# A change to a kernel

A Trainium2 kernel in Tile for eight cores. Each change is traced through the code before it is run; then its result is given, and at the end why.

## The inputs

From the reference program:

~~~python
kernel_name = 'mk_hybrid_d1_jaxref_r8_e79665'
~~~

The reference program's inputs, by name, type and shape, before any split over the cores:

~~~text
L0_attn_a_x: bfloat16 [8, 512, 128]
L0_attn_a_Wq: bfloat16 [128, 128]
L0_attn_a_bq: bfloat16 [128]
L0_attn_a_Wk: bfloat16 [128, 128]
L0_attn_a_bk: bfloat16 [128]
L0_attn_a_Wv: bfloat16 [128, 128]
L0_attn_a_bv: bfloat16 [128]
L0_attn_a_Wo: bfloat16 [128, 128]
L0_attn_a_bo: bfloat16 [128]
L0_attn_a_alpha: bfloat16 [16, 5]
L0_attn_a_phi: bfloat16 [16, 5]
L0_attn_a_temperature: bfloat16 [1]
L0_attn_a_gamma: bfloat16 [128]
L0_attn_a_beta: bfloat16 [128]
L0_attn_b_Wq: bfloat16 [128, 128]
L0_attn_b_bq: bfloat16 [128]
L0_attn_b_Wk: bfloat16 [128, 128]
L0_attn_b_bk: bfloat16 [128]
L0_attn_b_Wv: bfloat16 [128, 128]
L0_attn_b_bv: bfloat16 [128]
L0_attn_b_dist_emb: bfloat16 [511, 8]
L0_ffn_W_router: bfloat16 [128, 8]
L0_ffn_W_up: bfloat16 [8, 128, 512]
L0_ffn_W_down: bfloat16 [8, 512, 128]
L0_ffn_W_sh_up: bfloat16 [128, 512]
L0_ffn_W_sh_down: bfloat16 [512, 128]
~~~

## The kernel

This version passes the check below.

~~~python
import math
import numpy as np
import concourse.bass as bass
from concourse import mybir
F32 = mybir.dt.float32
BF = mybir.dt.bfloat16
F16 = mybir.dt.float16
I16 = mybir.dt.int16
AF = mybir.ActivationFunctionType
ALU = mybir.AluOpType
FREQS = [31.0, 37.0, 41.0, 43.0, 47.0]
NB = 4
H = 16
TWO_PI = 2.0 * math.pi
def input_shard_spec():
    return {"L0_attn_a_x": (("core_a", "core_b", "hbm"), None, None)}
def _consts():
    p = np.arange(128)
    c = {}
    c["ident"] = np.eye(128)
    c["rev"] = np.eye(128)[::-1]
    c["maskh"] = (p[:, None] // 8 == np.arange(16)[None])
    c["lq"] = (p[:, None] % 8 == p[None] % 8)
    lk = np.zeros((128, 2, 128))
    for hf in range(2):
        lk[:, hf, :] = (p[:, None] % 8 == hf * 4 + p[None] % 4)
    c["lk"] = lk.reshape(128, 256)
    c["mq"] = (np.arange(16)[None] == 15 - p[:, None] // 8)
    c["mk"] = (np.arange(32)[None] == 31 - p[:, None] // 4)
    pad = np.zeros((128, 512))
    for h in range(16):
        for d in range(8):
            pad[h * 8 + d, (h // 4) * 128 + 32 * (h % 4) + d] = 1
    c["pad"] = pad
    r9 = np.zeros((128, 128)); r10 = np.zeros((128, 128)); r8 = np.zeros((128, 128)); ro = np.zeros((128, 128))
    for h in range(16):
        r9[h, 32 * (h % 4) + 9] = 1
        r10[h, 32 * (h % 4) + 10] = 1
    for g in range(4):
        r8[0, 32 * g + 8] = 192
        for r in (8, 9, 10):
            ro[0, 32 * g + r] = 1
    c["r9"], c["r10"], c["r8"], c["ro"] = r9, r10, r8, ro
    pr = np.zeros((128, 128))
    for h in range(16):
        for d in range(8):
            pr[h * 8 + d, 32 * (h % 4) + d] = 1
    c["pr"] = pr
    c["tm"] = (np.arange(4)[None] == p[:, None] // 32)
    tm5 = np.zeros((128, 4, 5))
    for h in range(16):
        tm5[h, h // 4, :] = 1
    c["tm5"] = tm5.reshape(128, 20)
    c["id32"] = (p[:, None] % 32 == np.arange(32)[None])
    c["sm"] = (p[:, None] // 32 == np.arange(4)[None])
    names = ["sm", "id32", "ident", "rev", "maskh", "lq", "lk", "mq", "mk", "pad", "r9", "r10", "r8", "ro", "pr", "tm", "tm5"]
    off, parts, o = {}, [], 0
    for n in names:
        a = np.asarray(c[n], np.float32)
        off[n] = (o, a.shape[1])
        o += a.shape[1]
        parts.append(a)
    return np.concatenate(parts, 1).astype(np.float16), off
def kernel(tc, ins, outs):
    nc = tc.nc
    out = outs[0]
    cst_np, coff = _consts()
    cst_d = nc.inline_tensor(cst_np, name="kconst")
    from contextlib import ExitStack
    with ExitStack() as es:
        E = es.enter_context
        sb = E(tc.sbuf_pool(name="sb", bufs=1))
        wk = E(tc.sbuf_pool(name="wk", bufs=2))
        wks = E(tc.sbuf_pool(name="wks", bufs=8))
        psu = E(tc.psum_pool(name="psu", bufs=4))
        wk3 = E(tc.sbuf_pool(name="wk3", bufs=3))
        wk1 = E(tc.sbuf_pool(name="wk1", bufs=1))
        ps = E(tc.psum_pool(name="ps", bufs=1))
        psm = E(tc.psum_pool(name="psm", bufs=2))
        dr = E(tc.tile_pool(name="dr", bufs=1, space=bass.MemoryType.DRAM))
        nc.scalar.preload_act_table_set("silu_and_others")
        x_bf = sb.tile([128, NB, 128], BF, name="x_bf")
        xsrc = ins["L0_attn_a_x"][0].rearrange("(b p) d -> p b d", p=128)
        nc.sync.dma_start(out=x_bf[:], in_=xsrc)
        cst = sb.tile([128, cst_np.shape[1]], F16, name="cst")
        nc.scalar.dma_start(out=cst[:], in_=cst_d[:, :])
        def C(n):
            o, w = coff[n]
            return cst[:, o:o + w]
        wn = sb.tile([128, 7, 128], BF, name="wn")
        bcol_bf = sb.tile([128, 4], BF, name="bcol_bf")
        small = sb.tile([128, 1], BF, name="small")
        phi = sb.tile([128, 5], BF, name="phi")
        alf = sb.tile([128, 5], BF, name="alf")
        brow = sb.tile([128, 5, 128], BF, name="brow")
        de = sb.tile([128, 4, 8], BF, name="de")
        nc.vector.memset(phi[:], 0.0)
        nc.vector.memset(alf[:], 0.0)
        nc.vector.memset(de[:], 0.0)
        wnames = ["a_Wk", "a_Wq", "a_Wv", "a_Wo", "b_Wk", "b_Wq", "b_Wv"]
        nc.sync.dma_start(out=wn[:, 0, :], in_=ins["L0_attn_a_Wk"][:, :])
        nc.scalar.dma_start(out=wn[:, 1, :], in_=ins["L0_attn_a_Wq"][:, :])
        nc.sync.dma_start(out=bcol_bf[:, 0:1], in_=ins["L0_attn_a_bk"][:].unsqueeze(1))
        nc.scalar.dma_start(out=bcol_bf[:, 1:2], in_=ins["L0_attn_a_bq"][:].unsqueeze(1))
        nc.sync.dma_start(out=phi[0:16, :], in_=ins["L0_attn_a_phi"][:, :])
        nc.scalar.dma_start(out=small[:, 0:1], in_=ins["L0_attn_a_temperature"][:].partition_broadcast(128))
        nc.sync.dma_start(out=alf[0:16, :], in_=ins["L0_attn_a_alpha"][:, :])
        nc.scalar.dma_start(out=wn[:, 2, :], in_=ins["L0_attn_a_Wv"][:, :])
        nc.sync.dma_start(out=brow[:, 0, :], in_=ins["L0_attn_a_bv"][:].partition_broadcast(128))
        for i in range(3, 7):
            nc.sync.dma_start(out=wn[:, i, :], in_=ins["L0_attn_" + wnames[i]][:, :])
        for i, n in enumerate(["b_bk", "b_bq"]):
            nc.sync.dma_start(out=bcol_bf[:, 2 + i:3 + i], in_=ins["L0_attn_" + n][:].unsqueeze(1))
        for i, n in enumerate(["a_bo", "a_gamma", "a_beta", "b_bv"]):
            nc.sync.dma_start(out=brow[:, 1 + i, :], in_=ins["L0_attn_" + n][:].partition_broadcast(128))
        nc.sync.dma_start(out=de[:, 0:3, :], in_=ins["L0_attn_b_dist_emb"][0:384, :].rearrange("(c p) d -> p c d", p=128))
        nc.sync.dma_start(out=de[0:127, 3, :], in_=ins["L0_attn_b_dist_emb"][384:511, :])
        wr = sb.tile([128, 8], BF, name="wr")
        nc.sync.dma_start(out=wr[:], in_=ins["L0_ffn_W_router"][:, :])
        wup = sb.tile([128, 9, 512], BF, name="wup")
        wdn = sb.tile([128, 36, 128], BF, name="wdn")
        nc.sync.dma_start(out=wup[:, 0:8, :], in_=ins["L0_ffn_W_up"][:, :, :].rearrange("e d h -> d e h"))
        nc.sync.dma_start(out=wup[:, 8, :], in_=ins["L0_ffn_W_sh_up"][:, :])
        nc.sync.dma_start(out=wdn[:, 0:32, :], in_=ins["L0_ffn_W_down"][:, :, :].rearrange("e (c p) d -> p (e c) d", p=128))
        nc.sync.dma_start(out=wdn[:, 32:36, :], in_=ins["L0_ffn_W_sh_down"][:, :].rearrange("(c p) d -> p c d", p=128))
        nhalf = sb.tile([128, 4], F32, name="nhalf")
        nc.gpsimd.memset(nhalf[:], -0.5)
        phalf = sb.tile([128, 8], F32, name="phalf")
        nc.gpsimd.memset(phalf[:], 0.5)
        ones = sb.tile([128, 128], F16, name="ones")
        nc.gpsimd.memset(ones[:], 1.0)
        zeros = sb.tile([128, 128], F16, name="zeros")
        nc.gpsimd.memset(zeros[:], 0.0)
        va = sb.tile([128, NB, H, 9], F16, name="va")
        nc.gpsimd.memset(va[:], 1.0)
        vb = sb.tile([128, NB, H, 9], F16, name="vb")
        nc.gpsimd.memset(vb[:], 1.0)
        def layer_stats(xins):
            n = len(xins)
            mv = wk.tile([128, 4, 2], F32, name="mv")
            for i, xin in enumerate(xins):
                st = wk.tile([128, 6], F32, name=f"st{i}")
                nc.vector.bn_stats(out=st[:], in_=xin)
                nc.vector.bn_aggr(out=mv[:, i, :], in_=st[:])
            rs = wk.tile([128, 2, 4], F32, name="rs")
            nc.gpsimd.tensor_scalar(out=rs[:, 0, 0:n], in0=mv[:, 0:n, 1], scalar1=1.0, scalar2=1e-5, op0=ALU.mult, op1=ALU.add)
            nc.gpsimd.tensor_tensor(out=rs[:, 1, 0:n], in0=rs[:, 0, 0:n], in1=nhalf[:, 0:n], op=ALU.pow)
            return mv, rs
        def layernorm(xin, dst):
            mv, rs = layer_stats([xin])
            nc.vector.tensor_scalar(out=dst, in0=xin, scalar1=mv[:, 0, 0:1], scalar2=rs[:, 1, 0:1], op0=ALU.subtract, op1=ALU.mult)
        def transpose16(src, dst, eng=None):
            pt = psm.tile([128, 128], F16, name="m")
            nc.tensor.transpose(pt[:], src, C("ident"))
            nc.vector.tensor_copy(out=dst, in_=pt[:])
        mvA, rsA = layer_stats([x_bf[:, b, :] for b in range(NB)])
        padb = sb.tile([128, 512], BF, name="padb")
        nc.scalar.copy(out=padb[:], in_=C("pad"))
        identb = sb.tile([128, 128], BF, name="identb")
        nc.scalar.copy(out=identb[:], in_=C("ident"))
        wkq = sb.tile([128, 2, 512], BF, name="wkq")
        for w in range(2):
            pw = psu.tile([128, 512], F32, name="u")
            nc.tensor.matmul(pw[:], lhsT=wn[:, w, :], rhs=padb[:], start=True, stop=True)
            nc.scalar.copy(out=wkq[:, w, :], in_=pw[:])
        bcol = sb.tile([128, 4], F32, name="bcol")
        nc.vector.tensor_copy(out=bcol[:, 0:2], in_=bcol_bf[:, 0:2])
        tmp = sb.tile([128, 2], F32, name="tmp")
        nc.vector.tensor_scalar(out=tmp[:, 0:1], in0=small[:, 0:1], scalar1=-1.0, scalar2=None, op0=ALU.mult)
        nc.vector.tensor_tensor(out=tmp[:, 0:1], in0=tmp[:, 0:1], in1=small[:, 0:1], op=ALU.max)
        nc.vector.tensor_scalar(out=tmp[:, 0:1], in0=tmp[:, 0:1], scalar1=0.1, scalar2=math.sqrt(8.0), op0=ALU.add, op1=ALU.mult)
        nc.vector.reciprocal(out=tmp[:, 1:2], in_=tmp[:, 0:1])
        phs = sb.tile([128, 5], F32, name="phs")
        rnd = sb.tile([128, 5], F32, name="rnd")
        nc.vector.tensor_scalar(out=phs[:], in0=phi[:], scalar1=1.0 / TWO_PI, scalar2=None, op0=ALU.mult)
        nc.vector.tensor_scalar(out=rnd[:], in0=phs[:], scalar1=12582912.0, scalar2=12582912.0, op0=ALU.add, op1=ALU.subtract)
        nc.vector.tensor_tensor(out=phs[:], in0=phs[:], in1=rnd[:], op=ALU.subtract)
        phm = sb.tile([128, 2, 4, 5], F16, name="phm")
        phh = sb.tile([128, 2, 5], F16, name="phh")
        nc.vector.tensor_copy(out=phh[:, 0, :], in_=phs[:])
        nc.vector.tensor_tensor(out=phh[:, 1, :], in0=phs[:], in1=phh[:, 0, :], op=ALU.subtract)
        for w in range(2):
            nc.vector.tensor_tensor(out=phm[:, w], in0=phh[:, w, :].unsqueeze(1).to_broadcast([128, 4, 5]),
                                    in1=C("tm5").rearrange("p (t f) -> p t f", f=5), op=ALU.mult)
        bm = sb.tile([128, 2, 4], F16, name="bm")
        for w in range(2):
            nc.vector.tensor_scalar(out=bm[:, w, :], in0=C("tm"), scalar1=bcol[:, w:w + 1], scalar2=None, op0=ALU.mult)
        pb = psm.tile([128, 32], F32, name="m")
        nc.tensor.matmul(pb[:, 0:8], lhsT=C("pr"), rhs=bm[:].rearrange("p w t -> p (w t)"), start=True, stop=True)
        nc.tensor.matmul(pb[:, 8:12], lhsT=C("ro"), rhs=ones[:, 0:4], start=True, stop=True)
        nc.tensor.matmul(pb[:, 12:32], lhsT=C("r9"), rhs=phm[:, 0].rearrange("p t f -> p (t f)"), start=True, stop=False)
        nc.tensor.matmul(pb[:, 12:32], lhsT=C("r10"), rhs=phm[:, 1].rearrange("p t f -> p (t f)"), start=False, stop=False)
        nc.tensor.matmul(pb[:, 12:32], lhsT=C("r8"), rhs=ones[:, 0:20], start=False, stop=True)
        pbs = sb.tile([128, 32], F32, name="pbs")
        nc.vector.tensor_copy(out=pbs[:], in_=pb[:])
        qbias = sb.tile([128, 4], F32, name="qbias")
        nc.vector.tensor_tensor(out=qbias[:], in0=pbs[:, 4:8], in1=pbs[:, 8:12], op=ALU.add)
        ksc = sb.tile([128, 5], F32, name="ksc")
        for f in range(5):
            nc.vector.tensor_scalar(out=ksc[:, f:f + 1], in0=tmp[:, 1:2], scalar1=1.0 / FREQS[f], scalar2=None, op0=ALU.mult)
        kof = sb.tile([128, 4, 5], F32, name="kof")
        nc.vector.tensor_tensor(out=kof[:], in0=pbs[:, 0:4].unsqueeze(2).to_broadcast([128, 4, 5]),
                                in1=ksc[:].unsqueeze(1).to_broadcast([128, 4, 5]), op=ALU.mult)
        nc.vector.tensor_tensor(out=kof[:], in0=kof[:], in1=pbs[:, 12:32].rearrange("p (t f) -> p t f", f=5), op=ALU.add)
        smask = sb.tile([128, 4], F32, name="smask")
        nc.vector.tensor_copy(out=smask[:], in_=C("sm"))
        xnT = sb.tile([128, 512], F16, name="xnT")
        xnA = sb.tile([128, NB, 128], F16, name="xnA")
        ptx = ps.tile([128, 512], F16, name="G")
        for b in range(NB):
            nc.vector.tensor_scalar(out=xnA[:, b, :], in0=x_bf[:, b, :], scalar1=mvA[:, b, 0:1], scalar2=rsA[:, 1, b:b + 1], op0=ALU.subtract, op1=ALU.mult)
            nc.tensor.transpose(ptx[:, b * 128:(b + 1) * 128], xnA[:, b, :], C("ident"))
        nc.vector.tensor_copy(out=xnT[:], in_=ptx[:])
        k4 = sb.tile([128, 4, 16, 4, 32], F16, name="k4")
        k5 = sb.tile([128, 4, 512], F16, name="k5")
        def k_a(t4, fast):
            pk = ps.tile([128, 512], F32, name="G") if fast else psm.tile([128, 512], F32, name="m")
            nc.tensor.matmul(pk[:], lhsT=wkq[:, 0, t4 * 128:(t4 + 1) * 128], rhs=xnT[:], start=True, stop=True)
            nc.vector.tensor_scalar(out=k5[:, t4, :], in0=pk[:], scalar1=ksc[:, 4:5], scalar2=kof[:, t4, 4:5], op0=ALU.mult, op1=ALU.add)
            for f in range(4):
                src = pk[:].rearrange("p (a b) -> p a b", b=32)
                if fast and f % 2 == 0:
                    nc.scalar.activation(out=k4[:, t4, :, f, :], in_=src, func=AF.Identity, scale=ksc[:, f:f + 1], bias=kof[:, t4, f:f + 1])
                else:
                    nc.vector.tensor_scalar(out=k4[:, t4, :, f, :], in0=src, scalar1=ksc[:, f:f + 1],
                                            scalar2=kof[:, t4, f:f + 1], op0=ALU.mult, op1=ALU.add)
        qfs = {}
        def q_a(ib):
            qf = wk.tile([128, 4, 4, 128], F16, name="qf")
            qfs[ib] = qf
            q0 = wk.tile([128, 4, 128], F16, name="q0")
            pq = psm.tile([128, 4, 128], F32, name="m")
            for t4 in range(4):
                nc.tensor.matmul(pq[:, t4, :], lhsT=wkq[:, 1, t4 * 128:(t4 + 1) * 128], rhs=xnT[:, ib * 128:(ib + 1) * 128], start=True, stop=True)
            nc.vector.tensor_tensor(out=q0[:], in0=pq[:], in1=qbias[:].unsqueeze(2).to_broadcast([128, 4, 128]), op=ALU.add)
            for e in (0, 2, 1, 3):
                yield
                nc.vector.tensor_scalar(out=qf[:, e], in0=q0[:], scalar1=smask[:, e:e + 1], scalar2=None, op0=ALU.mult)
        for _ in q_a(0):
            pass
        k_a(0, True)
        wT = sb.tile([128, 7, 128], BF, name="wT")
        msc = sb.tile([128, 16], F32, name="msc")
        acol = sb.tile([128, 2, 16], BF, name="acol")
        w4 = sb.tile([128, H, 32], BF, name="w4")
        acf = sb.tile([128, H], F32, name="acf")
        ET = sb.tile([8, 2, 1024], F16, name="ET")
        TQ = sb.tile([128, 1008], F16, name="TQ")
        TK = sb.tile([128, 2, 992], F16, name="TK")
        def setup_a2():
            alx = wk1.tile([128, 2, 128], BF, name="alx")
            nc.vector.tensor_copy(out=alx[:, 0, :].rearrange("p (f j) -> p f j", f=4), in_=alf[:, 0:4].unsqueeze(2).to_broadcast([128, 4, 32]))
            nc.vector.tensor_copy(out=alx[:, 1, :], in_=alf[:, 4:5].to_broadcast([128, 128]))
            pa = psm.tile([128, 2, 16], F32, name="m")
            for w in range(2):
                nc.tensor.matmul(pa[:, w, :], lhsT=alx[:, w, :], rhs=identb[:, 0:16], start=True, stop=True)
            nc.vector.tensor_copy(out=acol[:], in_=pa[:])
            nc.gpsimd.tensor_tensor(out=w4[:], in0=C("id32").unsqueeze(1).to_broadcast([128, H, 32]),
                                    in1=acol[:, 0, :].unsqueeze(2).to_broadcast([128, H, 32]), op=ALU.mult)
            nc.vector.tensor_copy(out=acf[:], in_=pa[:, 1, :])
            pt = psm.tile([128, 5, 128], BF, name="m")
            for i in range(2, 7):
                nc.tensor.transpose(pt[:, i - 2, :], wn[:, i, :], identb[:])
            nc.vector.tensor_copy(out=wT[:, 2:7, :], in_=pt[:])
            pv_ = psm.tile([128, NB, 128], F32, name="m")
            for b in range(NB):
                nc.tensor.matmul(pv_[:, b, :], lhsT=xnT[:, b * 128:(b + 1) * 128], rhs=wT[:, 2, :], start=True, stop=True)
            for b in range(NB):
                nc.vector.tensor_tensor(out=va[:, b, :, 0:8], in0=pv_[:, b, :].rearrange("p (h d) -> p h d", d=8),
                                        in1=brow[:, 0, :].rearrange("p (h d) -> p h d", d=8), op=ALU.add)
        def setup_b():
            nc.vector.tensor_copy(out=bcol[:, 2:4], in_=bcol_bf[:, 2:4])
            nc.vector.tensor_copy(out=msc[:], in_=C("maskh"))
            revb = wk1.tile([128, 128], BF, name="revb")
            nc.vector.tensor_copy(out=revb[:], in_=C("rev"))
            for w in range(2):
                yield
                ep = psm.tile([8, 512], F32, name="m")
                for c in range(4):
                    n = 128 if c < 3 else 127
                    lo = 128 * c if w == 0 else (383 - 128 * c if c < 3 else 0)
                    nc.tensor.matmul(ep[:, lo:lo + n], lhsT=de[:, c, :], rhs=(identb[:, 0:n] if w == 0 else revb[:, 128 - n:128]), start=True, stop=True)
                if w == 0:
                    nc.vector.tensor_copy(out=ET[:, 0, 0:256], in_=ep[:, 255:511])
                    nc.vector.tensor_copy(out=ET[:, 0, 256:767], in_=ep[:, 0:511])
                    nc.vector.tensor_copy(out=ET[:, 0, 767:1024], in_=ep[:, 510:511].to_broadcast([8, 257]))
                else:
                    nc.vector.tensor_copy(out=ET[:, 1, 0:256], in_=ep[:, 0:1].to_broadcast([8, 256]))
                    nc.vector.tensor_copy(out=ET[:, 1, 256:767], in_=ep[:, 0:511])
                    nc.vector.tensor_copy(out=ET[:, 1, 767:1023], in_=ep[:, 0:256])
                    nc.vector.tensor_copy(out=ET[:, 1, 1023:1024], in_=ep[:, 0:1])
            ed = dr.tile([2, 8, 1024], F16, name="ed")
            for w in range(2):
                nc.sync.dma_start(out=ed[w], in_=ET[:, w, :])
            yield
            e0, e1 = ed[0], ed[1]
            for a in range(16):
                nc.sync.dma_start(out=TQ[a * 8:a * 8 + 8, :], in_=e1[:, a:a + 1008])
            for a in range(32):
                nc.sync.dma_start(out=TK[a * 4:a * 4 + 4, :, :], in_=e0[:, a:a + 992].rearrange("(h d) c -> d h c", h=2))
        x1 = sb.tile([128, NB, 128], F32, name="x1")
        x2 = sb.tile([128, NB, 128], F32, name="x2")
        x3 = sb.tile([128, NB, 128], F32, name="x3")
        def step(q):
            while q:
                try:
                    return next(q[0]) or "s"
                except StopIteration:
                    q.pop(0)
            return False
        def run_bg(n):
            for _ in range(n):
                r = step(bgs)
                if r in ("w", False):
                    step(aux)
        def W(n):
            for _ in range(n):
                yield "w"
        aux = []
        bgs = []
        pend = []
        cur = {"busy": False, "pv": None}
        def flush_pair(k):
            if not pend:
                return
            ib, g, sns, pv, st = pend[0]
            if k in (0, 2):
                hh = k // 2
                h = 4 * (g // 2) + g % 2 + 2 * hh
                G = ps.tile([128, 512], F32, name="G")
                for jt in range(NB):
                    for gq in range(4):
                        nc.tensor.matmul(G[32 * gq:32 * gq + 32, jt * 128:(jt + 1) * 128], lhsT=w4[:, h, :], rhs=sns[1 + jt][:, hh, gq * 128:(gq + 1) * 128],
                                         start=True, stop=True)
                gs = wk.tile([128, 512], F32, name="gs")
                nc.vector.scalar_tensor_tensor(out=gs[:], in0=sns[0][:, hh, :], scalar=acf[:, h:h + 1], in1=G[:], op0=ALU.mult, op1=ALU.add)
                st[hh] = gs
            if k in (1, 3):
                hh = k // 2
                t = wk.tile([128, 512], F16, name="t")
                nc.scalar.activation(out=t[:], in_=st[hh][:], func=AF.Tanh, scale=0.5)
                st[hh] = t
            if k in (2, 4):
                hh = k // 2 - 1
                h = 4 * (g // 2) + g % 2 + 2 * hh
                for jt in range(NB):
                    nc.tensor.matmul(pv[:, h, :], lhsT=st[hh][:, jt * 128:(jt + 1) * 128], rhs=va[:, jt, h, :],
                                     start=False, stop=(h == H - 1 and jt == NB - 1), skip_group_check=True)
            if k == 4:
                pend.pop(0)
                if g == H // 2 - 1:
                    bgs.append(post(ib, pv))
        def attn_a(ib, qf):
            while cur["busy"]:
                run_bg(1)
            pvf = ps.tile([128, 272], F32, name="pv")
            pv = pvf[:, 0:144].rearrange("p (h d) -> p h d", d=9)
            for g in range(H // 2):
                if ib == 0 and g in (1, 3, 5):
                    k_a((g + 1) // 2, False)
                sns = []
                for f in range(5):
                    sn = wks.tile([128, 2, 512], BF, name="sn")
                    for hh in range(2):
                        u = psu.tile([128, 512], F32, name="u")
                        t4, sl = g // 2, g % 2 + 2 * hh
                        for jt in range(NB):
                            lt = k5[:, t4, jt * 128:(jt + 1) * 128] if f == 0 else k4[:, t4, 4 * (f - 1) + jt].rearrange("p f j -> p (f j)")
                            nc.tensor.matmul(u[:, jt * 128:(jt + 1) * 128], lhsT=lt, rhs=qf[:, sl, t4, :], start=True, stop=True)
                        low = u[:].bitcast(I16).rearrange("p (n two) -> p n two", two=2)[:, :, 0]
                        nc.scalar.activation(out=sn[:, hh, :], in_=low, func=AF.Sin, scale=TWO_PI / 65536.0)
                        if hh == 0:
                            run_bg(1)
                    sns.append(sn)
                    flush_pair(f)
                    if ib == 0 and g == 0 and f == 1:
                        setup_a2()
                        bgs.append(setup_b())
                    if f == 4 and g == 0:
                        nc.tensor.matmul(pvf[:], lhsT=zeros[:], rhs=xnT[:, 0:272], start=True, stop=False, skip_group_check=True)
                        for jt in range(NB):
                            nc.tensor.matmul(pvf[:, 0:144], lhsT=ones[:], rhs=va[:, jt].rearrange("p h d -> p (h d)"),
                                             start=False, stop=False, skip_group_check=True)
                        cur["pv"] = pvf
                    run_bg(1)
                pend.append((ib, g, sns, pv, {}))
        def post(ib, pv):
            den = wk.tile([128, H], F32, name="den")
            nc.vector.tensor_scalar(out=den[:], in0=pv[:, :, 8], scalar1=2e-10, scalar2=None, op0=ALU.add)
            nc.vector.reciprocal(out=den[:], in_=den[:])
            o = wk.tile([128, 128], F16, name="o")
            nc.vector.tensor_tensor(out=o[:].rearrange("p (h d) -> p h d", d=8), in0=pv[:, :, 0:8],
                                    in1=den[:].unsqueeze(2).to_broadcast([128, H, 8]), op=ALU.mult)
            yield from W(4)
            oT = wk.tile([128, 128], F16, name="oT")
            transpose16(o[:], oT[:])
            yield from W(2)
            py = psm.tile([128, 128], F32, name="m")
            nc.tensor.matmul(py[:], lhsT=oT[:], rhs=wT[:, 3, :], start=True, stop=True)
            y = wk.tile([128, 128], F32, name="y")
            nc.vector.tensor_tensor(out=y[:], in0=py[:], in1=brow[:, 1, :], op=ALU.add)
            mv, rs = layer_stats([y[:]])
            nc.vector.tensor_scalar(out=y[:], in0=y[:], scalar1=mv[:, 0, 0:1], scalar2=rs[:, 1, 0:1], op0=ALU.subtract, op1=ALU.mult)
            xb = wk.tile([128, 128], F32, name="xb")
            nc.gpsimd.tensor_tensor(out=xb[:], in0=x_bf[:, ib, :], in1=brow[:, 3, :], op=ALU.add)
            nc.vector.tensor_tensor(out=y[:], in0=y[:], in1=brow[:, 2, :], op=ALU.mult)
            nc.vector.tensor_tensor(out=x1[:, ib, :], in0=y[:], in1=xb[:], op=ALU.add)
            yield from W(3)
            cur["busy"] = ib < NB - 1
            yield from ffn(x1[:, ib, :], x2[:, ib, :], ib == NB - 1)
            cur["busy"] = False
            aux.append(qkv_b(ib))
        def ffn(xin, xout, tail=False):
            xn = wk.tile([128, 128], F16, name="xn")
            layernorm(xin, xn[:])
            yield from W(12)
            xT = wk.tile([128, 9, 128], F16, name="xT")
            transpose16(xn[:], xT[:, 8, :])
            yield from W(3)
            pl = psm.tile([128, 8], F32, name="m")
            nc.tensor.matmul(pl[:], lhsT=xT[:, 8, :], rhs=wr[:], start=True, stop=True)
            lg = wk.tile([128, 8], F32, name="lg")
            nc.vector.tensor_copy(out=lg[:], in_=pl[:])
            mx = wk.tile([128, 8], F32, name="mx")
            nc.vector.max(out=mx[:], in_=lg[:])
            pr = wk.tile([128, 8], F32, name="pr")
            nc.scalar.activation(out=pr[:], in_=lg[:], func=AF.Tanh, scale=0.5)
            nc.vector.tensor_scalar(out=pr[:], in0=pr[:], scalar1=0.5, scalar2=0.5, op0=ALU.mult, op1=ALU.add)
            cb = wk.tile([128, 8], F32, name="cb")
            sm = wk.tile([128, 1], F32, name="sm")
            nc.vector.scalar_tensor_tensor(out=cb[:], in0=lg[:], scalar=mx[:, 1:2], in1=pr[:], op0=ALU.is_ge, op1=ALU.mult, accum_out=sm[:])
            nc.vector.tensor_scalar(out=sm[:], in0=sm[:], scalar1=1e-6, scalar2=None, op0=ALU.add)
            nc.vector.reciprocal(out=sm[:], in_=sm[:])
            nc.vector.tensor_scalar(out=cb[:], in0=cb[:], scalar1=sm[:], scalar2=None, op0=ALU.mult)
            nc.gpsimd.tensor_tensor(out=cb[:], in0=cb[:], in1=phalf[:], op=ALU.pow)
            yield from W(14)
            dg = wk.tile([128, 8, 128], F16, name="dg")
            for e in range(8):
                if e == 4:
                    yield
                nc.vector.tensor_scalar(out=dg[:, e, :], in0=C("ident"), scalar1=cb[:, e:e + 1], scalar2=None, op0=ALU.mult)
            yield from W(3)
            for hf in range(2):
                px = psm.tile([128, 512], F32, name="m")
                nc.tensor.matmul(px[:], lhsT=xn[:], rhs=dg[:, 4 * hf:4 * hf + 4, :].rearrange("p e n -> p (e n)"), start=True, stop=True)
                nc.vector.tensor_copy(out=xT[:, 4 * hf:4 * hf + 4, :].rearrange("p e n -> p (e n)"), in_=px[:])
                yield
            py = ps.tile([128, 128], F32, name="G") if tail else None
            order = [8, 0, 1, 2, 3, 4, 5, 6, 7]
            hs = {}
            for n in range(11):
                if n < 9:
                    e = order[n]
                    pu = psm.tile([128, 4, 128], F32, name="m")
                    for c in range(4):
                        nc.tensor.matmul(pu[:, c, :], lhsT=wup[:, e, c * 128:(c + 1) * 128], rhs=xT[:, e, :], start=True, stop=True)
                    r = wk.tile([128, 512], BF, name="r")
                    if tail and e % 2:
                        nc.scalar.activation(out=r[:], in_=pu[:].rearrange("p c n -> p (c n)"), func=AF.Relu)
                    else:
                        nc.vector.tensor_scalar(out=r[:], in0=pu[:].rearrange("p c n -> p (c n)"), scalar1=0.0, scalar2=None, op0=ALU.max)
                    h2 = wk3.tile([128, 512], BF, name="h2")
                    (nc.vector if tail else nc.gpsimd).tensor_tensor(out=h2[:], in0=r[:], in1=r[:], op=ALU.mult)
                    hs[n] = h2
                    yield
                if n >= 2:
                    e = order[n - 2]
                    py_ = py[:] if tail else cur["pv"][:, 144:272]
                    for c in range(4):
                        nc.tensor.matmul(py_, lhsT=hs[n - 2][:, c * 128:(c + 1) * 128], rhs=wdn[:, e * 4 + c, :],
                                         start=(tail and e == 8 and c == 0), stop=(e == 7 and c == 3), skip_group_check=True)
                yield
                if n % 2:
                    yield "w"
            nc.vector.tensor_tensor(out=xout, in0=py_, in1=xin, op=ALU.add)
            yield
        kTs = sb.tile([128, NB, 128], F16, name="kTs")
        qTb = sb.tile([128, NB, 128], F16, name="qTb")
        kd = sb.tile([128, NB, 2, H, 128], F16, name="kd")
        def qkv_b(ib):
            xn = wk.tile([128, 128], F16, name="xnq")
            layernorm(x2[:, ib, :], xn[:])
            yield from W(7)
            xT = wk.tile([128, 128], F16, name="xTb")
            yield
            transpose16(xn[:], xT[:])
            yield from W(3)
            pk = psm.tile([128, 3, 128], F32, name="m")
            nc.tensor.matmul(pk[:, 0, :], lhsT=wT[:, 4, :], rhs=xT[:], start=True, stop=True)
            nc.tensor.matmul(pk[:, 1, :], lhsT=wT[:, 5, :], rhs=xT[:], start=True, stop=True)
            nc.tensor.matmul(pk[:, 2, :], lhsT=xT[:], rhs=wT[:, 6, :], start=True, stop=True)
            yield
            kq = wk.tile([128, 128], F16, name="kq")
            nc.vector.tensor_scalar(out=kq[:], in0=pk[:, 0, :], scalar1=bcol[:, 2:3], scalar2=None, op0=ALU.add)
            nc.vector.tensor_scalar(out=qTb[:, ib, :], in0=pk[:, 1, :], scalar1=bcol[:, 3:4], scalar2=None, op0=ALU.add)
            nc.vector.tensor_scalar(out=kTs[:, ib, :], in0=pk[:, 0, :], scalar1=bcol[:, 2:3], scalar2=1.0 / math.sqrt(8.0), op0=ALU.add, op1=ALU.mult)
            nc.vector.tensor_tensor(out=vb[:, ib, :, 0:8], in0=pk[:, 2, :].rearrange("p (h d) -> p h d", d=8),
                                    in1=brow[:, 4, :].rearrange("p (h d) -> p h d", d=8), op=ALU.add)
            km = wk1.tile([128, H, 128], F16, name="km")
            def kmask(q4):
                for h in range(4 * q4, 4 * q4 + 4):
                    nc.vector.tensor_scalar(out=km[:, h, :], in0=kq[:], scalar1=msc[:, h:h + 1], scalar2=None, op0=ALU.mult)
            yield
            kmask(0)
            yield
            for q4 in range(4):
                yield
                if q4 < 3:
                    kmask(q4 + 1)
                for hf in range(2):
                    pe = psm.tile([128, 512], F32, name="m")
                    nc.tensor.matmul(pe[:], lhsT=C("lk")[:, hf * 128:(hf + 1) * 128], rhs=km[:, 4 * q4:4 * q4 + 4, :].rearrange("p h i -> p (h i)"), start=True, stop=True)
                    nc.vector.tensor_tensor(out=kd[:, ib, hf, 4 * q4:4 * q4 + 4, :].rearrange("p h (a b) -> p (h a) b", b=32),
                                            in0=pe[:].rearrange("p (a b) -> p a b", b=32),
                                            in1=C("mk").unsqueeze(1).to_broadcast([128, 16, 32]), op=ALU.mult)
                    if hf == 0:
                        yield
        def q_b(ib):
            qmb = wk.tile([128, H, 128], F16, name="qmb")
            qd = wk.tile([128, H, 128], F16, name="qd")
            qb[ib] = (qmb, qd)
            nc.gpsimd.tensor_tensor(out=qmb[:], in0=qTb[:, ib, :].unsqueeze(1).to_broadcast([128, H, 128]),
                                    in1=C("maskh").unsqueeze(2).to_broadcast([128, H, 128]), op=ALU.mult)
            yield
            for q4 in range(4):
                pd = psm.tile([128, 512], F32, name="m")
                nc.tensor.matmul(pd[:], lhsT=C("lq"), rhs=qmb[:, 4 * q4:4 * q4 + 4, :].rearrange("p h i -> p (h i)"), start=True, stop=True)
                nc.vector.tensor_tensor(out=qd[:, 4 * q4:4 * q4 + 4, :].rearrange("p h (a b) -> p (h a) b", b=16),
                                        in0=pd[:].rearrange("p (a b) -> p a b", b=16),
                                        in1=C("mq").unsqueeze(1).to_broadcast([128, 32, 16]), op=ALU.mult)
                yield
        def score_b(jb, ib, hf):
            qmb, qd = qb[ib]
            S = [psu.tile([128, 512], F32, name="u") for _ in range(2)]
            for b in range(2):
                h0 = 8 * hf + 4 * b
                nc.tensor.matmul(S[b][:], lhsT=kTs[:, jb, :], rhs=qmb[:, h0:h0 + 4, :].rearrange("p h i -> p (h i)"),
                                 start=True, stop=False, skip_group_check=True)
            run_bg(2)
            for I in range(8):
                c0 = 128 * jb - 16 * (8 * ib + I) + 496
                for b in range(2):
                    h0 = 8 * hf + 4 * b
                    nc.tensor.matmul(S[b][:].rearrange("p (h i) -> p h i", h=4)[:, :, 16 * I:16 * I + 16],
                                     lhsT=TQ[:, c0:c0 + 128], rhs=qd[:, h0:h0 + 4, 16 * I:16 * I + 16],
                                     start=False, stop=False, skip_group_check=True)
            run_bg(2)
            for b in range(2):
                for hh in range(4):
                    h = 8 * hf + 4 * b + hh
                    for kf in range(2):
                        for g in range(4):
                            c1 = 128 * ib - (128 * jb + 32 * g) + 480
                            nc.tensor.matmul(S[b][32 * g:32 * g + 32, hh * 128:(hh + 1) * 128],
                                             lhsT=kd[:, jb, kf, h, 32 * g:32 * g + 32], rhs=TK[:, kf, c1:c1 + 128],
                                             start=False, stop=(hh == 3 and kf == 1), skip_group_check=True)
            p = wk.tile([128, 8, 128], BF, name="p")
            for b in range(2):
                nc.scalar.activation(out=p[:, 4 * b:4 * b + 4, :].rearrange("p h i -> p (h i)"), in_=S[b][:], func=AF.Exp)
            return p
        def value_b(jb, ib, hf, p):
            if jb == 0 and hf == 0 and ib in (0, 3):
                pvt[0] = ps.tile([128, 3, H, 9], F32, name="pv")
                nc.tensor.matmul(pvt[0][:].rearrange("p b h d -> p (b h d)"), lhsT=zeros[:], rhs=vb[:, 0:3].rearrange("p b h d -> p (b h d)"),
                                 start=True, stop=False, skip_group_check=True)
            pvB = pvt[0]
            for hh in range(8):
                h = 8 * hf + hh
                nc.tensor.matmul(pvB[:, ib % 3, h, :], lhsT=p[:, hh, :], rhs=vb[:, jb, h, :], start=False,
                                 stop=(jb == NB - 1 and hf == 1 and hh == 7), skip_group_check=True)
            if jb < NB - 1 or hf == 0:
                return
            den = wk.tile([128, H], F32, name="den")
            nc.vector.reciprocal(out=den[:], in_=pvB[:, ib % 3, :, 8])
            y = wk.tile([128, 128], F32, name="y")
            nc.vector.tensor_tensor(out=y[:].rearrange("p (h d) -> p h d", d=8), in0=pvB[:, ib % 3, :, 0:8],
                                    in1=den[:].unsqueeze(2).to_broadcast([128, H, 8]), op=ALU.mult)
            nc.vector.tensor_tensor(out=x3[:, ib, :], in0=y[:], in1=x2[:, ib, :], op=ALU.add)
            bgs.append(finish_b(ib))
        def finish_b(ib):
            res = wk.tile([128, 128], BF, name="res")
            yield from ffn(x3[:, ib, :], res[:], True)
            every = wk.tile([128, 8, 128], BF, name="every")
            with tc.collective(replica_groups=[list(range(8))], shared_outs=[every[:]], sems=1) as cc:
                (recv,) = cc.sems
                cc.remote_dma_broadcast_einops(every[:], res[:], remote_sem=recv, repeat="R p f -> S p R f")
                cc.wait_inc(recv, 16, acquire=[every[:]])
            nc.sync.dma_start(out=out.rearrange("r (b p) d -> b p r d", p=128)[ib], in_=every[:])
            yield
        qb = {}
        with tc.manual_schedule(engines={mybir.EngineType.PE, mybir.EngineType.Activation}):
            for ib in range(NB):
                while ib > 0 and ib not in qfs:
                    step(aux)
                while any(a.__name__ == "q_a" for a in aux):
                    step(aux)
                if ib < NB - 1:
                    aux.insert(0, q_a(ib + 1))
                attn_a(ib, qfs[ib])
            for k in range(5):
                flush_pair(k)
            pvt = [None]
            while len(bgs) > 1 or len(aux) > 0:
                run_bg(1)
            for _ in q_b(0):
                pass
            units = [(j, i) for i in (0, 1) for j in range(3)] + [(3, 0), (3, 1)] + [(j, i) for i in (2, 3) for j in range(4)]
            PRE = {(0, 0): 1, (3, 1): 2, (1, 2): 3}
            prev = None
            for jb, ib in units:
                if (jb, ib) in PRE:
                    bgs.insert(0, q_b(PRE[(jb, ib)]))
                if (jb, ib) == (3, 0):
                    while bgs or aux:
                        run_bg(1)
                while ib not in qb or (ib in qb and jb == 0 and bgs and bgs[0].__name__ == "q_b"):
                    run_bg(1)
                for hf in range(2):
                    p = score_b(jb, ib, hf)
                    if prev:
                        value_b(*prev)
                    prev = (jb, ib, hf, p)
                    run_bg(3)
        value_b(*prev)
        while bgs:
            run_bg(1)
~~~

## The check

Each version is built for the chip and then run in the instruction-level simulator with its race detector on. The run must end, and the outputs must be finite and agree with the reference within bounds. A version can fail by a data race, a semaphore race, a deadlock, NaN or inf, wrong values, a read of memory that it has not written, or a refusal by the build. The simulator fills memory that was never written with NaN and refuses most reads of bytes that still belong to an earlier tile. Tile gives a tile its slot at its first write; tiles of one tag take their slots in the order in which the code first writes them, while other ready work may be reordered; a deadlock over slots is found when the kernel is built.

## Change 1, to the kernel above

~~~diff
--- before.py
+++ after.py
@@ -213,17 +213,21 @@
         nc.vector.tensor_copy(out=xnT[:], in_=ptx[:])
         k4 = sb.tile([128, 4, 16, 4, 32], F16, name="k4")
         k5 = sb.tile([128, 4, 512], F16, name="k5")
+        kdone = set()
         def k_a(t4, fast):
             pk = ps.tile([128, 512], F32, name="G") if fast else psm.tile([128, 512], F32, name="m")
             nc.tensor.matmul(pk[:], lhsT=wkq[:, 0, t4 * 128:(t4 + 1) * 128], rhs=xnT[:], start=True, stop=True)
+            yield
             nc.vector.tensor_scalar(out=k5[:, t4, :], in0=pk[:], scalar1=ksc[:, 4:5], scalar2=kof[:, t4, 4:5], op0=ALU.mult, op1=ALU.add)
             for f in range(4):
+                yield
                 src = pk[:].rearrange("p (a b) -> p a b", b=32)
                 if fast and f % 2 == 0:
                     nc.scalar.activation(out=k4[:, t4, :, f, :], in_=src, func=AF.Identity, scale=ksc[:, f:f + 1], bias=kof[:, t4, f:f + 1])
                 else:
                     nc.vector.tensor_scalar(out=k4[:, t4, :, f, :], in0=src, scalar1=ksc[:, f:f + 1],
                                             scalar2=kof[:, t4, f:f + 1], op0=ALU.mult, op1=ALU.add)
+            kdone.add(t4)
         qfs = {}
         def q_a(ib):
             qf = wk.tile([128, 4, 4, 128], F16, name="qf")
@@ -238,7 +242,8 @@
                 nc.vector.tensor_scalar(out=qf[:, e], in0=q0[:], scalar1=smask[:, e:e + 1], scalar2=None, op0=ALU.mult)
         for _ in q_a(0):
             pass
-        k_a(0, True)
+        for _ in k_a(0, True):
+            pass
         wT = sb.tile([128, 7, 128], BF, name="wT")
         msc = sb.tile([128, 16], F32, name="msc")
         acol = sb.tile([128, 2, 16], BF, name="acol")
@@ -311,7 +316,7 @@
         def run_bg(n):
             for _ in range(n):
                 r = step(bgs)
-                if r in ("w", False):
+                if r in ("w", False) and aux:
                     step(aux)
         def W(n):
             for _ in range(n):
@@ -319,6 +324,7 @@
         aux = []
         bgs = []
         pend = []
+        lock, qdone, kvdone = [], set(), set()
         cur = {"busy": False, "pv": None}
         def flush_pair(k):
             if not pend:
@@ -356,8 +362,10 @@
             pvf = ps.tile([128, 272], F32, name="pv")
             pv = pvf[:, 0:144].rearrange("p (h d) -> p h d", d=9)
             for g in range(H // 2):
-                if ib == 0 and g in (1, 3, 5):
-                    k_a((g + 1) // 2, False)
+                while ib == 0 and g // 2 not in kdone:
+                    step(aux)
+                if ib == 0 and g == 3:
+                    bgs.append(setup_b())
                 sns = []
                 for f in range(5):
                     sn = wks.tile([128, 2, 512], BF, name="sn")
@@ -375,7 +383,6 @@
                     flush_pair(f)
                     if ib == 0 and g == 0 and f == 1:
                         setup_a2()
-                        bgs.append(setup_b())
                     if f == 4 and g == 0:
                         nc.tensor.matmul(pvf[:], lhsT=zeros[:], rhs=xnT[:, 0:272], start=True, stop=False, skip_group_check=True)
                         for jt in range(NB):
@@ -391,7 +398,7 @@
             o = wk.tile([128, 128], F16, name="o")
             nc.vector.tensor_tensor(out=o[:].rearrange("p (h d) -> p h d", d=8), in0=pv[:, :, 0:8],
                                     in1=den[:].unsqueeze(2).to_broadcast([128, H, 8]), op=ALU.mult)
-            yield from W(4)
+            yield from W(3)
             oT = wk.tile([128, 128], F16, name="oT")
             transpose16(o[:], oT[:])
             yield from W(2)
@@ -413,7 +420,7 @@
         def ffn(xin, xout, tail=False):
             xn = wk.tile([128, 128], F16, name="xn")
             layernorm(xin, xn[:])
-            yield from W(12)
+            yield from W(6)
             xT = wk.tile([128, 9, 128], F16, name="xT")
             transpose16(xn[:], xT[:, 8, :])
             yield from W(3)
@@ -424,7 +431,9 @@
             mx = wk.tile([128, 8], F32, name="mx")
             nc.vector.max(out=mx[:], in_=lg[:])
             pr = wk.tile([128, 8], F32, name="pr")
+            yield from W(3)
             nc.scalar.activation(out=pr[:], in_=lg[:], func=AF.Tanh, scale=0.5)
+            yield from W(2)
             nc.vector.tensor_scalar(out=pr[:], in0=pr[:], scalar1=0.5, scalar2=0.5, op0=ALU.mult, op1=ALU.add)
             cb = wk.tile([128, 8], F32, name="cb")
             sm = wk.tile([128, 1], F32, name="sm")
@@ -433,7 +442,7 @@
             nc.vector.reciprocal(out=sm[:], in_=sm[:])
             nc.vector.tensor_scalar(out=cb[:], in0=cb[:], scalar1=sm[:], scalar2=None, op0=ALU.mult)
             nc.gpsimd.tensor_tensor(out=cb[:], in0=cb[:], in1=phalf[:], op=ALU.pow)
-            yield from W(14)
+            yield from W(6)
             dg = wk.tile([128, 8, 128], F16, name="dg")
             for e in range(8):
                 if e == 4:
@@ -445,6 +454,9 @@
                 nc.tensor.matmul(px[:], lhsT=xn[:], rhs=dg[:, 4 * hf:4 * hf + 4, :].rearrange("p e n -> p (e n)"), start=True, stop=True)
                 nc.vector.tensor_copy(out=xT[:, 4 * hf:4 * hf + 4, :].rearrange("p e n -> p (e n)"), in_=px[:])
                 yield
+            while lock:
+                yield "w"
+            lock.append(1)
             py = ps.tile([128, 128], F32, name="G") if tail else None
             order = [8, 0, 1, 2, 3, 4, 5, 6, 7]
             hs = {}
@@ -473,6 +485,7 @@
                 if n % 2:
                     yield "w"
             nc.vector.tensor_tensor(out=xout, in0=py_, in1=xin, op=ALU.add)
+            lock.pop()
             yield
         kTs = sb.tile([128, NB, 128], F16, name="kTs")
         qTb = sb.tile([128, NB, 128], F16, name="qTb")
@@ -515,13 +528,15 @@
                                             in1=C("mk").unsqueeze(1).to_broadcast([128, 16, 32]), op=ALU.mult)
                     if hf == 0:
                         yield
+            yield
+            kvdone.add(ib)
         def q_b(ib):
-            qmb = wk.tile([128, H, 128], F16, name="qmb")
-            qd = wk.tile([128, H, 128], F16, name="qd")
+            qmb = wk3.tile([128, H, 128], F16, name="qmb")
+            qd = wk3.tile([128, H, 128], F16, name="qd")
             qb[ib] = (qmb, qd)
             nc.gpsimd.tensor_tensor(out=qmb[:], in0=qTb[:, ib, :].unsqueeze(1).to_broadcast([128, H, 128]),
                                     in1=C("maskh").unsqueeze(2).to_broadcast([128, H, 128]), op=ALU.mult)
-            yield
+            yield from W(10)
             for q4 in range(4):
                 pd = psm.tile([128, 512], F32, name="m")
                 nc.tensor.matmul(pd[:], lhsT=C("lq"), rhs=qmb[:, 4 * q4:4 * q4 + 4, :].rearrange("p h i -> p (h i)"), start=True, stop=True)
@@ -529,6 +544,7 @@
                                         in0=pd[:].rearrange("p (a b) -> p a b", b=16),
                                         in1=C("mq").unsqueeze(1).to_broadcast([128, 32, 16]), op=ALU.mult)
                 yield
+            qdone.add(ib)
         def score_b(jb, ib, hf):
             qmb, qd = qb[ib]
             S = [psu.tile([128, 512], F32, name="u") for _ in range(2)]
@@ -576,7 +592,7 @@
             nc.vector.tensor_tensor(out=y[:].rearrange("p (h d) -> p h d", d=8), in0=pvB[:, ib % 3, :, 0:8],
                                     in1=den[:].unsqueeze(2).to_broadcast([128, H, 8]), op=ALU.mult)
             nc.vector.tensor_tensor(out=x3[:, ib, :], in0=y[:], in1=x2[:, ib, :], op=ALU.add)
-            bgs.append(finish_b(ib))
+            (bgs if ib % 2 == 0 else aux).append(finish_b(ib))
         def finish_b(ib):
             res = wk.tile([128, 128], BF, name="res")
             yield from ffn(x3[:, ib, :], res[:], True)
@@ -589,31 +605,27 @@
             yield
         qb = {}
         with tc.manual_schedule(engines={mybir.EngineType.PE, mybir.EngineType.Activation}):
+            aux.extend([k_a(1, False), k_a(2, False), k_a(3, False)])
             for ib in range(NB):
-                while ib > 0 and ib not in qfs:
-                    step(aux)
-                while any(a.__name__ == "q_a" for a in aux):
+                while ib not in qfs or any(a.__name__ == "q_a" for a in aux):
                     step(aux)
                 if ib < NB - 1:
-                    aux.insert(0, q_a(ib + 1))
+                    aux.append(q_a(ib + 1))
+                else:
+                    aux.extend([q_b(0), q_b(1)])
                 attn_a(ib, qfs[ib])
             for k in range(5):
                 flush_pair(k)
+                run_bg(2)
             pvt = [None]
-            while len(bgs) > 1 or len(aux) > 0:
-                run_bg(1)
-            for _ in q_b(0):
-                pass
-            units = [(j, i) for i in (0, 1) for j in range(3)] + [(3, 0), (3, 1)] + [(j, i) for i in (2, 3) for j in range(4)]
-            PRE = {(0, 0): 1, (3, 1): 2, (1, 2): 3}
-            prev = None
+            units = [(0, 0), (1, 0), (0, 1), (1, 1), (2, 0), (2, 1), (0, 2), (1, 2), (2, 2), (3, 0), (3, 1), (3, 2), (0, 3), (1, 3), (2, 3), (3, 3)]
+            started, prev = set(), None
             for jb, ib in units:
-                if (jb, ib) in PRE:
-                    bgs.insert(0, q_b(PRE[(jb, ib)]))
-                if (jb, ib) == (3, 0):
-                    while bgs or aux:
-                        run_bg(1)
-                while ib not in qb or (ib in qb and jb == 0 and bgs and bgs[0].__name__ == "q_b"):
+                if (jb, ib) == (2, 0):
+                    aux.insert(0, q_b(2))
+                if (jb, ib) == (3, 1):
+                    aux.insert(0, q_b(3))
+                while not (ib in qdone and jb in kvdone):
                     run_bg(1)
                 for hf in range(2):
                     p = score_b(jb, ib, hf)
@@ -621,6 +633,6 @@
                         value_b(*prev)
                     prev = (jb, ib, hf, p)
                     run_bg(3)
-        value_b(*prev)
-        while bgs:
+            value_b(*prev)
+        while bgs or aux:
             run_bg(1)
~~~

### Trace

1. The hunks in order.
- `k_a` becomes a generator that holds its PSUM tile (tag "m" or "G") across yields, and adds to `kdone`.
- `k_a(0, True)` is drained at once.
- `run_bg` gains `and aux`.
- `lock`, `qdone` and `kvdone` are new Python state.
- `attn_a` waits on `kdone`; `setup_b()` is appended at g == 3.
- `post` and `ffn` have different `W` counts; `ffn` brackets its down-projection with `lock` (tags "G", "r", "h2", or the columns `cur["pv"][:, 144:272]`).
- `qkv_b` sets `kvdone`.
- `q_b` moves `qmb` and `qd` to `wk3` (three slots), waits `W(10)` and sets `qdone`.
- `finish_b` of odd `ib` goes to `aux`.
- The driver queues k_a and q_b in `aux`, reorders `units`, removes the drains before phase B and before (3, 0), and moves `value_b(*prev)` inside the manual schedule.

2. k_a. Does every reader find k4 and k5 written? `while ib == 0 and g // 2 not in kdone: step(aux)` runs before the matmuls of each g, and `aux` starts with k_a(1), k_a(2), k_a(3). Each takes 6 nexts. The ten `run_bg` calls of g = 0 find `bgs` empty and step `aux`, so k_a(1) ends before g = 2. The while loop covers the others, and terminates because the heads are k_a generators.

3. Can the held pk block tag "m" (2 slots)? During g = 0, `setup_a2()` allocates pa, pt and pv_ while a pk may be open. PE is in order, so a later tile may wait for pk's readers. With fast False those readers are all DVE `tensor_scalar`, needing only pk, ksc and kof, none of them later PE work. No cycle. The pk of `qkv_b`, held across one yield, is read by DVE operations that also need only earlier PE work.

4. setup_b at g == 3. It writes bcol[:, 2:4], msc, TQ and TK. It needs 4 nexts from `bgs`. The first users are `qkv_b(0)` and `score_b`, after post(0), which joins the FIFO `bgs` in attn_a(1). Closed by that order.

5. pv has one slot. ffn(ib) accumulates into `cur["pv"][:, 144:272]`, the pvf of ib + 1. Must it end before the next pvf is written? Yields of post plus ffn: 3+2+3 = 8; then 6+3+3+2+6 = 20; 1+3 = 4 around dg; 2 for px; 9+11+5 = 25; 1 last. That makes 60, so the 61st next finishes. post(ib) is appended at f = 4 of g = 0, leaving 1 + 70 = 71 calls in that attn_a. It finishes with ten to spare, and nobody else holds `lock` in phase A. The old counts give 9+29+4+2+25+1 = 70 yields, 71 nexts, which just fits and confirms the count.

6. Does q_b(1), queued at the start of ib = 3, precede qkv_b(1)? post(1) ended at call 61 of attn_a(2) and executed `aux.append(qkv_b(ib))`. The list then reads qkv_b(1), q_b(0), q_b(1). `qkv_b` needs 24 nexts and writes qTb at the 13th.
 For qkv_b(1): 11 nexts in attn_a(2), 9 more before post(2) appears. post(2) then yields "w" 31 + 5 = 36 times: 4 steps end qkv_b(1), and q_b(0) and q_b(1), 14 yields each, end by the 32nd. So qdone = {0, 1} and kvdone = {0, 1} before phase B. qTb is written before each q_b reads it.

7. q_b(2) is put at the FRONT of `aux` at (2, 0), ahead of any unfinished qkv_b(2). Would it read qTb[:, 2] unwritten? post(2) ends at call 61 of attn_a(3); qkv_b(2) then takes 11 nexts there. The flush loop's `run_bg(2)` at k = 0..3 adds 8 with `bgs` empty, giving 19, past the 13th. The first four units step further. The write precedes the read.

8. q_b(3) is inserted at (3, 1). `while not (ib in qdone and jb in kvdone)` at (3, 0) required 3 in kvdone, so qkv_b(3) is complete. Its qmb and qd are fourth tiles for three slots and take those of q_b(0), whose last readers are both halves of score_b(3, 0), already issued. No cycle.

9. Phase B now starts before post(3) is finished. Its pv tile needs pvf(3) released: ffn(2) is finished (step 5), and post(3)'s reads of pv are emitted by the `run_bg(2)` after `flush_pair(4)`. post(3) itself is tail and uses "G", with all flush_pair uses of G already issued. No later PE work is needed for the release.

10. The first `value_b` multiplies zeros by `vb[:, 0:3]` while vb[:, 2] may be unfinished. vb was filled with `memset(vb[:], 1.0)`, so the bytes are finite, and Tile orders later DVE writes after this read. The matmul opens the accumulation with start=True over those columns, consistent with the Trainium skill on PSUM: later matmuls without the flag add where the bit is set.

11. Order of units. ib 0..2 all have jb = 0..3 before (0, 3), where the second pv tile appears with `ib in (0, 3)`. value_b(3, 2, 1) is issued during (0, 3) hf 0, before value_b(0, 3, 0) writes the new tile. jb == 3 is last for each ib, so `den` reads a full sum.

12. Two ffns can now interleave, one at the head of `bgs` and one at the head of `aux`. Tags xn, xT, dg, lg, mx, pr, cb and sm have two slots each, and at most two ffns are open. The single G, and r and h2, lie between `lock.append(1)` and `lock.pop()`. A lock waiter yields "w", so `run_bg` steps the other list; a holder in `bgs` advances directly. The inserted q_b takes no lock. The final `while bgs or aux` ends. The moved Tanh reads lg and writes pr, both still owned.

13. finish_b. The collective block contains no yield, so each is emitted whole and in the same order on every core; res and every get slots at first write and keep two slots each. The old code also interleaved finish_b(0) with units inside the manual schedule.

14. Space. qmb and qd grow by 8,192 bytes per partition. Sums: sb about 111,000; wk about 42,500; wks 16,384; wk3 3,072 + 24,576 = 27,648; wk1 4,864. Total about 202,400, against about 208 KiB by the Trainium skill's SBUF page. About 10 KiB remains.

15. Weighing. No fault survives. The riskiest new access is q_b(2)'s read of qTb[:, 2] after a front insertion; the flush loop's `run_bg(2)` closes it with nineteen nexts against thirteen. Residual doubt lies in the unseen collective and scheduler internals with interleaved tails. The forecast is a pass.

Verdict before the run: it passes the check (chance of passing: 82 in 100).

### Result

The version passed the check.

## Why change 1 passed

A near version deadlocked:

~~~text
concourse.bass_interp.DeadlockException: Deadlock detected!
Tile qmb_5894 (needed by I-5896, InstTensorTensor from kernel.py::537) is waiting for a slot of tag 'qmb' (without tag= or offset=, a tile's tag is its name) of pool 'wk' (bufs=2); all of that tag's slots are held by qmb_3845, qmb_4062.
If the tiles on a line above must be live at the same time, raise bufs= for their tag or give some of them another tag.
Core 0, ins I-6068, InstMatmult from kernel.py::542 deadlocked waiting for instruction I-5896, InstTensorTensor from kernel.py::537 to complete in instruction I-6068
[cut]
~~~

From that version to this one:

~~~diff
--- before.py
+++ after.py
@@ -532,6 +532,6 @@
             kvdone.add(ib)
         def q_b(ib):
-            qmb = wk.tile([128, H, 128], F16, name="qmb")
-            qd = wk.tile([128, H, 128], F16, name="qd")
+            qmb = wk3.tile([128, H, 128], F16, name="qmb")
+            qd = wk3.tile([128, H, 128], F16, name="qd")
             qb[ib] = (qmb, qd)
             nc.gpsimd.tensor_tensor(out=qmb[:], in0=qTb[:, ib, :].unsqueeze(1).to_broadcast([128, H, 128]),
~~~

The tightest place is the slot count of `qmb` and `qd` under the new order of `units`. `q_b(0)` and `q_b(1)` are written before phase B, and `score_b` still reads both at (3, 0) and (3, 1). `(0, 2)` comes earlier in the list, and `while not (ib in qdone and jb in kvdone)` puts every `q_b(2)` matmul ahead of it. PE keeps the written order inside `manual_schedule`, so three tiles of each tag must be live together. `wk3.tile([128, H, 128], F16, name="qmb")` supplies three slots, and so does the line for `qd`. `q_b(3)` enters at (3, 1), after both halves of `score_b(3, 0)`, and reuses the slots of `q_b(0)`.

The near version took both tiles from `wk`. Its message has qmb_5894 waiting for a slot of pool 'wk' (bufs=2), with qmb_3845 and qmb_4062 holding both; likely these are `q_b(2)` against `q_b(0)` and `q_b(1)`. Matmul I-6068 waits for I-5896, the write of that tile, while the `score_b(3, 0)` matmuls that would free a slot stand behind it. The message gives the slot rule; the code's order gives the count. The kernel before the change kept two slots safe because its units finished ib 0 and 1 at (3, 0), (3, 1) before any `(j, 2)`.

On a chip. No chip run of this version is shown, and a pass in the simulator leaves that open.

The trace in hindsight. The forecast was right. Step 8 decided it: the fourth `qmb` and `qd` take the slots of `q_b(0)` after `score_b(3, 0)` is issued. It did not spell out that `q_b(2)` needs a third slot, and step 15 ranked the read of `qTb[:, 2]` as riskier. Recounted, the main numbers hold: 60 yields against 71 calls, 24 nexts with `qTb` written at the 13th, and 8,192 bytes of growth. One premise is false: step 10 says `vb[:, 2]` may be unfinished at the first `value_b`, but `qkv_b(2)` writes it in the same 13th next as `qTb[:, 2]`, which by step 7's count comes before phase B, so that matmul reads the finished values and no later write of `vb[:, 2]` has to be ordered after it. The pass settles, for the simulator, step 15's doubt about the collective and interleaved tails. Step 13's reading of the collective rested on unseen internals.

To carry over. When a unit list is reordered on an engine held in written order, count how many tiles of each tag lie between first write and last read at the worst point. Compare that count with `bufs`, and check that each reused slot's last reader, where it sits on that engine or needs later work there, is issued before the matmul needing the new tile.
